# A change to a kernel

A Trainium2 kernel in Tile. Each change is traced through the code before it is run; then its result is given, and at the end why.

## The inputs

From the reference program:

~~~python
kernel_name = 'mk_conv_attn_hybrid_d2_conv_nchw128_f0ea8f'
~~~

The reference program's inputs, by name, type and shape:

~~~text
x: float32 [4, 128, 64, 64]
L0_conv_w_off: float32 [18, 128, 3, 3]
L0_conv_b_off: float32 [18]
L0_conv_w_mask: float32 [9, 128, 3, 3]
L0_conv_b_mask: float32 [9]
L0_conv_weight: float32 [128, 128, 3, 3]
L0_conv_bias: float32 [128]
L1_attn_rx_theta: float32 [8]
L1_attn_ry_theta: float32 [8]
L1_attn_w_comb: float32 [128, 128]
L1_attn_b_comb: float32 [128]
L1_attn_w1: float32 [512, 8]
L1_attn_b1: float32 [512]
L1_attn_w2: float32 [128, 512]
L1_attn_b2: float32 [128]
L1_attn_g1: float32 [128]
L1_attn_beta1: float32 [128]
L1_attn_g2: float32 [128]
L1_attn_beta2: float32 [128]
L1_ffn_router_w: float32 [128, 8]
L1_ffn_router_b: float32 [8]
L1_ffn_expert_w: float32 [8, 128, 128]
L1_ffn_expert_b: float32 [8, 128]
~~~

## The kernel

This version passes the check below. Parts that the changes do not touch are left out, as marked.

~~~python
import math
from contextlib import ExitStack
import concourse.bass as bass
import concourse.tile as tile
from concourse import mybir
from concourse.masks import make_identity
from concourse._compat import with_exitstack
F32 = mybir.dt.float32
I32 = mybir.dt.int32
F32R = mybir.dt.float32r
AF = mybir.ActivationFunctionType
ALU = mybir.AluOpType
# ... lines 13 to 18 left out
DRAM = bass.MemoryType.DRAM
P = 128
C = 128
HH = 64
WW = 64
NPOS = HH * WW
NBLK = NPOS // P
CH = 512
NCH = NPOS // CH
KK = 9
HEADS = 16
HD = 8
NGRP = 4
# ... lines 32 to 36 left out
ROUND = 12582912.0
LAG = 2
LOTS = ([range(8)], [range(8)], [range(4), range(4, 8)], [[c] for c in range(8)])
# ... lines 40 to 62 stand in the diff
        self.deferred.append((when, emit))
    def flush(self, until=None):
        while self.deferred:
            due = min(self.deferred, key=lambda d: d[0])
            if until is not None and due[0] > until:
                return
            self.deferred.remove(due)
            due[1]()
    def add(self, name, gen, rank, first=False):
        job = dict(name=name, gen=gen, rank=rank, late=not first, ready=self.now, need=None)
        if self._next(job):
            self.queue.append(job)
            self._sort()
    def _sort(self):
        self.queue.sort(key=lambda j: (j["rank"], j["late"]))
    def _next(self, job):
        job["need"] = next(job["gen"], None)
        return job["need"] is not None
    def _run(self, job):
        pe, dve, lat, hold, _ = job["need"]
# ... lines 83 to 89 stand in the diff
        if pe and hold is not None:
            self.bank = end
            self.lock = job if hold else None
        job["ready"] = end + lat if lat >= 0.0 and (pe or lat) else self.now
        self.floor = 0.0
        if not self._next(job):
            self.queue.remove(job)
        job["ready"] = max(job["ready"], self.floor)
    def _fits(self, job, backlog):
        pe, dve, lat, hold, after = job["need"]
        if max(job["ready"], after) > self.now + 0.3:
            return False
        if (dve or not pe) and self.dve - self.now > backlog:
            return False
        return not pe or hold is None or not (
# ... lines 105 to 124 stand in the diff
                j["rank"] = rank
        self._sort()
    def has(self, name):
        return any(j["name"] == name for j in self.queue)
    def force(self, name):
        def begin(job):
            pe, dve, lat, hold, after = job["need"]
            return max(self.now, job["ready"], after, self.dve - 2.0, self.bank if pe else 0.0)
        jobs = [j for j in self.queue if j["name"] == name]
        if self.lock in jobs:
            jobs = [j for j in jobs if j is self.lock or not j["need"][0]]
        elif self.lock is not None:
            jobs = [self.lock]
        job = min(jobs, key=begin)
        self.now = begin(job)
        self.credit = 0.0
        self.flush(self.now)
        self._run(job)
    def gathered(self):
        self.pool = max(self.pool, self.now + 0.3) + 3.9
        return self.pool + 2.8
# ... lines 146 to 151 stand in the diff
            left = [j for j in self.queue if name is None or j["name"] == name]
            if not left:
                return
            job = left[0] if left[0]["need"][3] is None else self.lock or left[0]
            self._run(job)
FREE = -1.0
def need(pe=0.0, dve=0.0, lat=0.0, hold=False, after=0.0):
    return pe, dve, lat, hold, after
def ve(n, ops=1):
    return ops * (0.17 + n / 960.0)
MM256 = 0.44
MM128 = 0.23
def tr(n):
# ... lines 165 to 188 left out
):
    nc = tc.nc
    NB = x.shape[0]
    xf = x.rearrange("b c h w -> b c (h w)")
    of = out.rearrange("b c h w -> b c (h w)")
    cpool = ctx.enter_context(tc.tile_pool(name="const", bufs=1))
    big = ctx.enter_context(tc.tile_pool(name="big", bufs=1))
    work = ctx.enter_context(tc.tile_pool(name="work", bufs=2))
    dram = ctx.enter_context(tc.tile_pool(name="table", bufs=1, space=DRAM))
    ps_s = ctx.enter_context(tc.tile_pool(name="ps_s", bufs=3, space=PSUM))
    ps_a = ctx.enter_context(tc.tile_pool(name="ps_a", bufs=1, space=PSUM))
    ps_m = ctx.enter_context(tc.tile_pool(name="ps_m", bufs=1, space=PSUM))
    beside = Beside()
# ... lines 202 to 208 left out
            return ps_s.tile([P, 2, 512], F32, tag="sc", name=name)[:, 0, :]
        return ps_m.tile([P, 512], F32, tag="misc", name=name)
# ... lines 211 to 227 left out
    def load(ap, shape, name, late=False):
        t = cpool.tile(shape, F32, name=name)
        fill(t, ap, late)
        return t
# ... lines 232 to 235 left out
    gm = load(gmean, [P, P], "gm")
    NTAB = 2
    tabs = [dram.tile([TW * TW + 1, 2 * C], F32, name=f"tab{i}") for i in range(NTAB)]
    def borders(tab, queue):
        zero = work.tile([P, 4, 4, P], F32, tag="st", name="zero", bufs=NST)
# ... lines 241 to 243 left out
        queue.dma_start(out=tab[TW * TW :], in_=zero[:1, 0])
        for s in (0, TW - 2):
            queue.dma_start(out=tv[s : s + 2].rearrange("y x c -> x y c"), in_=zero)
            queue.dma_start(out=tv[2 : TW - 2, s : s + 2, :], in_=zero[: TW - 4])
    borders(tabs[0], nc.scalar)
    wom_sb = cpool.tile([P, KK, 32], F32, name="wom_sb")
    nc.vector.memset(wom_sb, 0.0)
    nc.scalar.dma_start(out=wom_sb[:, :, :27], in_=wom)
    bom_sb = cpool.tile([P, 1], F32, name="bom_sb")
# ... lines 253 to 259 stand in the diff
    ry_sb = load_bc(ry, HD, "ry_sb", True)
    wcomb_sb = load(wcomb, [P, C], "wcomb_sb", True)
    b1_sb = load(b1, [P, FFN // P], "b1_sb", True)
    w2_sb = load(w2, [P, FFN // P, C], "w2_sb", True)
# ... lines 264 to 271 left out
    ew_sb = load(ew, [P, NE, C], "ew_sb", True)
    eb_sb = load(eb, [NE, C], "eb_sb", True)
    w1_4 = work.tile([32, FFN], F32, tag="f2", name="w1_4", bufs=NF2)
    for i in range(4):
        fill(w1_4[HD * i : HD * (i + 1), :], w1, True)
    is_lo = cpool.tile([32, 1], F32, name="is_lo")
    is_hi = cpool.tile([32, 1], F32, name="is_hi")
    pick = ident[:32, :32].rearrange("p (r l d) -> p l r d", l=2, d=HD)
    w1_h = work.tile([32, FFN], F32R, tag="f2", name="w1_h", bufs=NF2)
# ... lines 281 to 287 left out
        yield need(dve=2 * cost)
        for part in (PI2_A, PI2_B):
            nc.vector.scalar_tensor_tensor(a, n, -part, a, ALU.mult, ALU.add)
        yield need(dve=3 * cost)
        nc.vector.tensor_scalar(n, a, -1.0, -math.pi / 2.0, ALU.mult, ALU.add)
        nc.vector.scalar_tensor_tensor(a, a, -math.pi / 2.0, n, ALU.add, ALU.max)
        yield need(dve=2 * cost)
        nc.vector.tensor_tensor(n, a, a, ALU.mult)
        nc.vector.tensor_scalar(r, n, -SIN[-1], None, ALU.mult)
        yield need(dve=(len(SIN) - 1) * cost)
        for c in SIN[-2::-1]:
            nc.vector.scalar_tensor_tensor(r, r, -c, n, ALU.add, ALU.mult)
        yield need(dve=cost)
        nc.vector.scalar_tensor_tensor(dst, r, -1.0, a, ALU.add, ALU.mult)
    def rsqrt(dst, var, eps, n, tag):
        t = work.tile([P, n], F32, tag=tag, name=tag)
        nc.vector.tensor_scalar(t, var, eps, None, ALU.add)
        beside.later(
# ... lines 306 to 308 left out
    cry = cpool.tile([P, HD], F32, name="cry")
    cry_n = cpool.tile([P, HD], F32, name="cry_n")
    cry_r = cpool.tile([P, HD], F32, name="cry_r")
# ... lines 312 to 318 left out
        for _ in cosine(cry, ry_sb, cry_n, cry_r, 0.0):
            pass
    NFX = 1
# ... lines 322 to 337 stand in the diff
    rdd = parked([HEADS, HD, CH // HD], "rdd", NB)
# ... lines 339 to 348 stand in the diff
            yield need(dve=ve(512))
            nc.vector.bn_stats(st[:, i, :], xc[:, 512 * i : 512 * (i + 1)])
        yield need(dve=0.3, lat=0.3)
        mv = work.tile([P, 2], F32, tag="gn_mv", name=f"gn_mv{b}")
        nc.vector.bn_aggr(mv, st)
        yield need(pe=0.31, dve=0.4, lat=0.3)
# ... lines 355 to 361 left out
        yield need(pe=0.31, dve=0.2, lat=0.2)
        pv = misc(f"gn_pv{b}")
        nc.tensor.matmul(pv[:, 0:1], lhsT=gm, rhs=d, start=True, stop=True)
        rs = work.tile([P, 1], F32, tag="gn_rs", name=f"gn_rs{b}")
# ... lines 366 to 372 stand in the diff
        for ch in range(NBLK // 8):
            yield need(dve=ve(1024), lat=0.3)
            part = xc[:, 1024 * ch : 1024 * (ch + 1)]
            nc.vector.tensor_scalar(part, part, mg, rs, ALU.subtract, ALU.mult)
            if b == 0 and ch == 3:
                tok = spare(f"tok{b}_{ch}").rearrange("p (i c) -> p i c", c=C)[:, :8]
            else:
                tok = work.tile([P, 3, 4 * C], F32, tag="v", name=f"tok{b}_{ch}", bufs=NV)
                tok = tok.rearrange("p k (q c) -> p (k q) c", c=C)[:, :8]
            for i in range(0, 8, 4):
                yield need(pe=tr(4), dve=ve(512), lat=FREE)
# ... lines 384 to 392 left out
            def put(ch=ch, tok=tok):
                for par in range(2):
                    for k in range(2):
                        y0 = 16 * ch + par + 2 - k
                        queue = nc.scalar if b == 0 and par == 1 and ch < 3 else nc.sync
                        queue.dma_start(
                            out=tv[y0 : y0 + 15 : 2, 2 : 2 + WW, k].rearrange("y x c -> x y c"),
                            in_=tok[WW * par : WW * (par + 1)],
                        )
            beside.later(beside.dve, put)
    def offsets(b, xn, idx, wt, rest):
        xn3 = xn.rearrange("p (h w) -> p h w", w=WW)
        HB = NBLK // 2
        def temp(name, n, half):
            return work.tile([P, HB, n], F32, tag="p2", name=f"{name}{b}_{half}", bufs=NP2)
        def products(half, got):
            for n, k in enumerate((4, 0, 1, 2, 3, 5, 6, 7, 8)):
                for top in range(0, 8, 4):
# ... lines 411 to 416 left out
                    for c in range(4):
                        r0 = 32 * half + 8 * c
# ... lines 419 to 426 left out
            oc = work.tile([P, 512], F32, tag="p2", name=f"oc{b}_{half}", bufs=NP2)
            nc.vector.tensor_scalar(oc, po, bom_sb, None, ALU.add)
            yield need(pe=tr(4), dve=ve(432), lat=0.2)
            om = temp("om", 27, half)
            got.append(om)
            pt = misc(f"oc_ps{b}_{half}")
# ... lines 433 to 438 left out
                pt.rearrange("p (i c k) -> p i c k", c=4, k=32)[:, :, :, :27],
            )
        def rows_and_weights(half, om):
# ... lines 442 to 450 stand in the diff
            nc.vector.tensor_scalar(fl, p, ROUND, None, ALU.add)
            nc.vector.tensor_scalar(fl, fl, ROUND, None, ALU.subtract)
            nc.vector.tensor_tensor(up, fl, p, ALU.is_gt)
# ... lines 454 to 464 left out
            nc.vector.tensor_tensor(idx[:, blk, :], ix, of_axis(fl, 1), ALU.add)
            yield need(dve=ve(288))
            nc.vector.tensor_scalar(up, p, -1.0, 1.0, ALU.mult, ALU.add)
            for dy in range(2):
                yield need(dve=ve(144, 3), lat=0.2)
                nc.vector.tensor_tensor(ix, of_axis(p if dy else up, 0), mk, ALU.mult)
                for dx in range(2):
                    nc.vector.tensor_tensor(
                        wt[:, blk, :, 2 * dx + dy], ix, of_axis(p if dx else up, 1), ALU.mult
                    )
        got = []
# ... lines 476 to 479 left out
    def deform(b, tab, idx, wt, rest):
# ... lines 481 to 484 left out
        issued = 0
        def early(n):
            return b == 0 and n < 3 * 12
        def gather(last):
            nonlocal issued
            while issued < len(units) and issued <= last + (4 if early(issued) else 2):
                n = issued
                issued += 1
                _, kg, j = units[n]
# ... lines 494 to 504 left out
        sent = 0.0
        moved = []
        gather(-1)
        for n, (ch, kg, j) in enumerate(units):
# ... lines 509 to 514 left out
            v, landed = ahead.pop(0)
# ... lines 516 to 525 left out
            if b == 0 and ch < 2:
                if n % 12 == 0:
                    while len(summed) < ch:
                        yield need(lat=0.5)
                    sT = big.tile([P, KK, CH], F32, tag="xs", name=f"sT_first{ch}")
                yield need(pe=tr(3), lat=FREE, hold=True)
                pt = misc(f"sT_ps{j}_{kg}")
                for k in range(3):
                    nc.tensor.transpose(pt[:, P * k : P * (k + 1)], v[:, k, :C], ident)
                def move(sT=sT, kg=kg, i=j % 4, pt=pt):
                    nc.vector.tensor_copy(
                        sT[:, 3 * kg : 3 * kg + 3, P * i : P * (i + 1)],
                        pt[:, : 3 * P].rearrange("p (k c) -> p k c", c=P),
                    )
                moved.append(move)
                beside.later(beside.now + 0.8, lambda n=n: gather(n))
                if n % 12 == 11:
                    yield need(pe=0.01, dve=ve(384))
                    moved.pop()()
                    featuring.append(True)
                    beside.add("prepare", convolved(b, ch, sT), 0.5, True)
                    if ch == 0:
                        yield from rest
                continue
# ... lines 550 to 556 stand in the diff
                    in_=v[:, k, :C].rearrange("p (c i) -> p c i", i=32),
                )
            beside.later(beside.dve, lambda n=n: gather(n))
            if j % 4 < 3:
                continue
            while kg == 0 and len(featuring) > 1:
                yield need(lat=1.0)
            def put(ch=ch, kg=kg, tr9=tr9):
                for o in range(4):
                    nc.sync.dma_start(
                        out=smd[ch % 2][:, 3 * kg : 3 * kg + 3, :, o].rearrange(
                            "i k c n -> i (k c) n"
                        ),
                        in_=tr9[32 * o : 32 * (o + 1), :3].rearrange("p k c j t -> p (k c) (j t)"),
                    )
            sent = beside.dve
            beside.later(sent, put)
            if kg == 2:
                while len(summed) < ch if b == 0 else featuring:
                    yield need(lat=1.0)
                featuring.append(True)
                beside.later(
# ... lines 579 to 583 left out
    def convolved(b, ch, sT=None):
# ... lines 585 to 590 left out
        def get(kg):
            for c in range(4):
                nc.sync.dma_start(
                    out=sT[32 * c : 32 * (c + 1), 3 * kg : 3 * kg + 3],
                    in_=smd[ch % 2][:, 3 * kg : 3 * kg + 3, c].rearrange("i k o n -> i k (o n)"),
                )
# ... lines 597 to 622 left out
        yield need(pe=tr(4), dve=ve(512))
# ... lines 624 to 632 left out
    def layer_norm_stats(src, mean, rstd, tag):
        mv = work.tile([P, 4, 2], F32, tag=f"{tag}_mv", name=f"{tag}_mv")
        for i in range(4):
            if i % 2 == 0:
                yield need(dve=2 * (ve(128) + 0.15))
            st = work.tile([P, 6], F32, tag=f"{tag}_st", name=f"{tag}_st", bufs=4)
            nc.vector.bn_stats(st, src[:, i, :])
            nc.vector.bn_aggr(mv[:, i, :], st)
        yield need(dve=0.2, lat=0.2)
# ... lines 642 to 649 left out
    def features(b, ch, x2, mean, rstd):
        yield from layer_norm_stats(x2, mean, rstd, "lt")
        def temp(name, shape=(P, 4 * C), dt=F32):
            return work.tile(list(shape), dt, tag="p2", name=f"{name}{b}_{ch}", bufs=NP2)
        fx, f4 = fxs[ch % NFX]
        xt, a, n, r = temp("xt"), temp("ra"), temp("rn"), temp("rr")
        yield need(dve=ve(128, 4))
        normalized(xt.rearrange("p (i c) -> p i c", c=C), x2, mean, rstd)
        beside.later(
            beside.dve,
            lambda: nc.sync.dma_start(out=xtd[b][ch].rearrange("p i c -> p (i c)"), in_=xt),
        )
        yield need(dve=ve(512, 2))
        a8 = a.rearrange("p (h d) -> p h d", d=HD)
        x8 = xt.rearrange("p (h d) -> p h d", d=HD)
        nc.vector.tensor_tensor(a8, x8, rx_sb[:, None, :].to_broadcast([P, 64, HD]), ALU.add)
        yield from cosine(a, a, n, r, ve(512))
        c8 = a.rearrange("p (j h d) -> p j h d", j=4, d=HD)
        q8 = n.rearrange("p (j h d) -> p j h d", j=4, d=HD)
        yield need(dve=ve(64, 7))
        nc.vector.tensor_tensor(q8[:, :, :, 0], c8[:, :, :, 1], c8[:, :, :, 2], ALU.mult)
        for d in range(3, HD):
            nc.vector.tensor_tensor(q8[:, :, :, 0], q8[:, :, :, 0], c8[:, :, :, d], ALU.mult)
        yield need(dve=ve(64, 7), lat=0.2)
        nc.vector.tensor_tensor(q8[:, :, :, 1], c8[:, :, :, 0], c8[:, :, :, 1], ALU.mult)
        for d in range(2, HD):
            nc.vector.tensor_tensor(q8[:, :, :, d], q8[:, :, :, d - 1], c8[:, :, :, d], ALU.mult)
# ... lines 677 to 683 stand in the diff
        for i in range(4):
            nc.tensor.transpose(pt[:, P * i : P * (i + 1)], n[:, P * i : P * (i + 1)], ident)
        hi, lo = temp("hiT"), temp("loT")
        nc.vector.tensor_copy(hi.bitcast(F32R), pt)
        nc.vector.tensor_tensor(lo.bitcast(F32R), pt, hi, ALU.subtract)
        def put(part, fT):
            kd = kTd[b % 2][ch].rearrange("(h l r d) n -> l r h d n", l=2, r=2, d=HD)
            qd = qTd[b % 2][ch].rearrange("(h r l d) n -> l r h d n", l=2, r=2, d=HD)
            for rep in range(2):
                nc.sync.dma_start(out=kd[part, rep], in_=fT)
                nc.sync.dma_start(out=qd[part, rep], in_=fT)
        beside.later(beside.dve - ve(512), lambda: put(0, hi))
        beside.later(beside.dve, lambda: put(1, lo))
        prepared[b, ch] = beside.dve + 9.0
        featuring.pop(0)
    def prepare(b):
        xs = big.tile([P, KK, CH], F32, tag="xs", name=f"xc{b}")
# ... lines 701 to 708 left out
        yield need(lat=8.0)
        got = []
# ... lines 711 to 723 left out
    def temp2(name, shape=(P, 4, C)):
        return work.tile(list(shape), F32, tag="f2", name=name, bufs=NF2)
    def transposed(src, tag, got):
        yield need(pe=tr(4), dve=ve(512), lat=0.2)
# ... lines 728 to 730 left out
        t = temp2(f"{tag}T", (P, 512))
        nc.vector.tensor_copy(t, pt)
        got.append(t)
    def attention_out(b, ch, r, aT, a4):
        yield need(dve=ve(512))
        nc.vector.tensor_tensor(r, r, bc4(b_comb), ALU.add)
        yield need(dve=ve(512), lat=0.2)
        nc.vector.tensor_tensor(aT, aT, a4.rearrange("p i c -> p (i c)"), ALU.mult)
        for i in range(4):
            if i % 2 == 0:
                yield need(pe=2 * MM128, dve=ve(512) if i else 0.0, lat=0.0 if i else FREE, hold=not i)
            if i == 0:
                po = misc(f"ao_ps{b}_{ch}")
            by_columns(
                po[:, C * i : C * (i + 1)], aT[:, P * i : P * (i + 1)], wcomb_sb, True, True
# ... lines 746 to 749 left out
        yield from layer_norm_stats(r, m, rs, "ln")
        yield need(dve=ve(128, 4))
        normalized(a4, r, m, rs)
# ... lines 753 to 759 stand in the diff
        zf = z3[0]
        yield need(dve=3 * ve(32))
        nc.vector.tensor_copy(zf, a4[:, :, :HD])
        yield from cosine(zf, *z3, ve(32))
        zx = work.tile([P, 4, 4, HD], F32, tag="zx", name=f"zx{b}_{ch}")
        yield need(dve=ve(32, 4), lat=0.2)
        nc.vector.tensor_tensor(zf, zf, cry[:, None, :].to_broadcast([P, 4, HD]), ALU.mult)
# ... lines 767 to 769 left out
        yield need(pe=tr(4), dve=ve(512), lat=0.2)
# ... lines 771 to 775 left out
        zT = work.tile([32, 512], F32R, tag="f2", name=f"zT{b}_{ch}", bufs=NF2)
        nc.vector.tensor_copy(zT, pz[:32, :])
        hT = []
        for f in range(FFN // P):
# ... lines 780 to 782 left out
            h = temp2(f"h{b}_{ch}_{f}", (P, 512))
            nc.vector.tensor_scalar(h, ph, b1_sb[:, f : f + 1], 0.0, ALU.add, ALU.max)
            hT.append(h)
        yield need(dve=ve(512))
        nc.vector.tensor_tensor(a4, a4, bc4(b2), ALU.add)
        for i in range(4):
            for f in range(FFN // P):
                if f % 2 == 0:
                    last = i == 3 and f == 2
                    yield need(pe=2 * MM128, dve=ve(512) if last else 0.0, lat=0.0 if last else FREE, hold=not last)
# ... lines 793 to 798 left out
        nc.vector.tensor_tensor(a4, a4, pf.rearrange("p (i c) -> p i c", c=C), ALU.add)
        m = work.tile([P, 4], F32, tag="ln_m", name=f"m2{b}_{ch}")
        rs = work.tile([P, 4], F32, tag="ln_r", name=f"r2{b}_{ch}")
        yield from layer_norm_stats(a4, m, rs, "ln")
        yield need(dve=ve(128, 4))
        normalized(a4, a4, m, rs)
# ... lines 805 to 810 stand in the diff
        m = work.tile([P, 4], F32, tag="ln_m", name=f"m3{b}_{ch}")
        rs = work.tile([P, 4], F32, tag="ln_r", name=f"r3{b}_{ch}")
        yield from layer_norm_stats(x4, m, rs, "ln")
        yield need(dve=ve(128, 4), lat=0.2)
        u = temp2(f"u{b}_{ch}")
        normalized(u, x4, m, rs)
        got = []
        yield from transposed(u, f"u{b}_{ch}", got)
        uT = got.pop()
# ... lines 820 to 826 left out
        yield need(pe=MM128, dve=ve(128), lat=0.2)
# ... lines 828 to 835 left out
        yield need(pe=tr(1), dve=ve(32, 3), lat=2.0)
# ... lines 837 to 858 left out
        yield need(dve=ve(32, 3), lat=0.2)
# ... lines 860 to 862 left out
        yield need(pe=tr(4), dve=ve(512), lat=0.2)
# ... lines 864 to 878 left out
        for i in range(4):
            ws = [temp2(f"eo{b}_{ch}_{i}_{hf}") for hf in range(2)]
            for hf in range(2):
                for part in range(2):
                    yield need(pe=MM256, dve=ve(512) if part else 0.0, lat=FREE, hold=not part)
                    if part == 0:
                        pe = misc(f"e_ps{b}_{ch}_{i}_{hf}")
                    e0 = 4 * hf + 2 * part
                    by_columns(
                        pe[:, 256 * part : 256 * (part + 1)], uT[:, P * i : P * (i + 1)],
# ... lines 889 to 900 left out
            nc.vector.tensor_tensor(x4[:, i, :], x4[:, i, :], w[:, 0, :], ALU.add)
        got = []
        yield from transposed(x4, f"y{b}_{ch}", got)
        y = got.pop()
        beside.later(
            beside.dve,
# ... lines 907 to 943 stand in the diff
            nc.sync.dma_start(out=partd[g][sc], in_=cu)
            storing.discard((g, sc))
        storing.add((g, sc))
# ... lines 947 to 973 stand in the diff
            room[0] -= 1
            emit()
        else:
            asking.append(emit)
    def returned():
        if asking:
# ... lines 980 to 1018 stand in the diff
        while done:
            yield from finish(*done.pop(0))
        active.pop()
    def load_keys(key, slot):
# ... lines 1023 to 1029 stand in the diff
    def load_queries(run):
        b, g, sc = runs[run][:3]
        if run not in queries and (b, sc) in prepared:
            q = work.tile([P, CH], F32R, tag="qT", name=f"qT{run}", bufs=3)
            nc.sync.dma_start(out=q.bitcast(F32), in_=qTd[b % 2][sc][P * g : P * (g + 1)])
            queries[run] = q
            landing[run] = beside.now + 4.0
    def scores(run, t):
        b, g = runs[run][:2]
        ps = [
            ps_s.tile([P, 2, 512], F32, tag="sc", name=f"sc{run}_{t}_{pr}") for pr in range(2)
        ]
        kT, qT = keys[b, g, t // 4][0], queries[run]
# ... lines 1043 to 1050 left out
        es = []
        for pr in range(2):
            e = work.tile([P, 2, 512], F32, tag="e", name=f"e{run}_{t}_{pr}", bufs=6)
            nc.scalar.activation(e, ps[pr], AF.Exp, scale=1.0 / math.sqrt(HD))
            es.append(e)
        return es
# ... lines 1057 to 1085 stand in the diff
            add_run(0, g, sc, new, kind)
        for sc in new:
            add_run(0, g, sc, [*had, *new], FIRST)
    for c in range(2):
        for g in range(NGRP):
# ... lines 1091 to 1094 left out
    opening = len(runs)
    for g in range(2, NGRP):
        extend(g, range(2), [2, 3], MORE)
    for sc in range(4):
# ... lines 1099 to 1112 stand in the diff
        ends.append(ends[-1] + len(r[3]))
    of_batch = {runs[i][0]: ends[i + 1] for i in range(len(runs))}
    touched = {}
# ... lines 1116 to 1123 stand in the diff
            continue
        if len(held) < NCH:
            slot, after = len(held), -1
        else:
            def idle(slot):
                ns = touched[held[slot]]
                coming = [m for m in ns if m >= n]
                return (-min(coming[0] - n, 60) if coming else -60), max(m for m in ns if m < n)
            slot = min(held, key=idle)
            after = idle(slot)[1]
        held[slot] = key
        loads.append((key, slot, after, n))
    def load_next(n, wanted=()):
        for load in loads[:8]:
            key, slot, after, _ = load
            if key[:1] + key[2:] not in prepared or prepared[key[0], key[2]] > beside.now:
                continue
            if any(l[1] == slot for l in loads[: loads.index(load)]):
                continue
            if n > after + (0 if key in wanted else 1):
                loads.remove(load)
                load_keys(key, slot)
    def at_hand(step, n):
# ... lines 1147 to 1154 stand in the diff
            load_next(n, wanted)
        load_queries(run)
        if missing() or run not in queries:
            return False
        early = b == 0 and run < opening + 40
        return not early or max([landing[run]] + [landing[k] for k in wanted]) <= beside.now
    es = []
    n = issued = begun = 0
    beside.rate = 1.0
    with tc.manual_schedule(engines={PE, DVE, SP, POOL}):
        alone.append(True)
        beside.add("prepare", prepare(0), 2)
        while (0, 0) not in prepared:
            beside.force("prepare")
        beside.flush()
        alone.clear()
# ... lines 1171 to 1176 stand in the diff
                    beside.force("prepare")
                else:
                    beside.now += beside.STEP
                    beside.flush(beside.now)
                continue
            run, t = steps[n]
            b, g, sc, ts, kind = runs[run]
            following = runs[run + 1] if run + 1 < len(runs) else None
            at = n - ends[run]
            streaming = run < opening
            for m in (n, n + 1):
                if m < issued and steps[m] in gives:
                    gives.remove(steps[m])
                    turn(es[m - n], *steps[m])
            beside.fills = 3 if run < 12 else 1
            if streaming:
                backlog = 1.5
            else:
                backlog = 0.4 if at >= len(ts) - 3 else 3.2
            if b + 1 < NB:
                share = (n - begun) / (of_batch[b] - 80 - begun)
                beside.rank("prepare", 2 if progress.get(b + 1, 0.0) > share else 0.5)
            beside.step(backlog)
            if issued <= n + LAG and issued < len(steps) and at_hand(issued, n):
                continue
            load_next(n)
            if t == ts[0]:
                if kind in (MORE, LAST):
                    if (g, sc) in storing:
                        beside.flush()
                    cu = work.tile([P, 512], F32, tag="cu", name=f"cu{run}", bufs=NCU)
                    nc.sync.dma_start(out=cu, in_=partd[g][sc])
# ... lines 1209 to 1219 stand in the diff
                    beside.drain("prepare")
                if at == 1:
# ... lines 1222 to 1234 stand in the diff
            if kind in (WHOLE, FIRST):
                cu = work.tile([P, 512], F32, tag="cu", name=f"cu{run}", bufs=NCU)
                nc.vector.tensor_copy(cu, acc)
            else:
                nc.vector.tensor_tensor(cu, cu, acc, ALU.add)
            if kind in (WHOLE, LAST):
# ... lines 1241 to 1243 left out
        alone.append(True)
        beside.drain()
def host_layout(i):
# ... lines 1247 to 1257 left out
    grid = np.stack([gy, gx], -1).reshape(NBLK, P, 18).transpose(1, 0, 2).astype(np.float32)
    ch = np.arange(C)
# ... lines 1260 to 1287 left out
def kernel(**inputs):
# ... lines 1289 to 1294 left out
    for name, t in host_layout(inputs).items():
        arrays[f"in_{name}_dram"] = t
        args.append(
            nc.dram_tensor(
# ... lines 1299 to 1302 left out
    args.append(nc.dram_tensor("out_0_dram", shape, F32, kind="ExternalOutput").ap())
# ... lines 1304 to 1307 left out
~~~

## The check

Each version is built for the chip and then run in the instruction-level simulator with its race detector on. The run must end, and the outputs must be finite and agree with the reference within bounds. A version can fail by a data race, a semaphore race, a deadlock, NaN or inf, wrong values, a read of memory that it has not written, or a refusal by the build. The simulator fills memory that was never written with NaN and refuses most reads of bytes that still belong to an earlier tile. Tile gives a tile its slot at its first write; tiles of one tag take their slots in the order in which the code first writes them, while other ready work may be reordered; a deadlock over slots is found when the kernel is built.

## Change 1, to the kernel above

~~~diff
--- before.py
+++ after.py
@@ -40,23 +40,28 @@
 NP2 = 7
 NV = 3
 NF2 = 11
-NST = 3
+NST = 2
+NET = 3
 NCU = 2
-QW = 12
+QW = HD + 1
 QG = 4 * QW
-QR = HEADS * QW + 24
+QR = HEADS * QW
+VS = 3 * QW
+VW = 4 * VS + 24
 PI2_A = 6.28125
 PI2_B = 2.0 * math.pi - PI2_A
 SIN = (-0.1666666596354223, 0.00833324210801853, -0.00019822735835019672, 2.6347445557912756e-06)
 class Beside:
     STEP = 1.82
-    RATE = 0.44
+    BASE = 1.45
+    RATE = 0.5
     LATE = 0.50
     def __init__(self):
         self.now = self.credit = self.dve = self.pool = self.bank = 0.0
         self.lock = None
         self.rate = self.RATE
         self.fills = 1
+        self.spent = 0.0
         self.queue = []
         self.deferred = []
     def later(self, when, emit):
@@ -83,7 +88,9 @@
         end = self.now
         if pe:
             end = self.now + 0.45 + pe
-            self.credit -= pe
+            self.spent += pe
+            if job["rank"] >= 0:
+                self.credit -= pe
         if dve:
             self.dve = max(self.dve, end + (0.2 if pe else 0.0)) + dve
             end = self.dve
@@ -105,20 +112,32 @@
             self.lock not in (None, job) or (self.lock is None and self.bank > self.now + 0.4)
         )
     def step(self, backlog):
-        self.now += self.STEP
+        self.now += max(self.STEP, self.BASE + self.spent)
+        self.spent = 0.0
         self.flush(self.now)
         self.credit = min(self.credit + self.rate, self.RATE)
         for fills, limit in ((False, min(0.8, backlog)), (True, backlog), (False, backlog)):
-            for _ in range(self.fills if fills else 8):
-                job = next(
-                    (j for j in self.queue
-                     if (j["need"][0] > 0) == fills and self._fits(j, limit)), None
-                )
-                if job is None or (
-                    fills and self.fills == 1 and self.credit - job["need"][0] < -self.LATE
-                ):
+            own = 0
+            for n in range(max(self.fills, 2) if fills else 8):
+                ready = [
+                    j for j in self.queue
+                    if (j["need"][0] > 0) == fills and self._fits(j, limit)
+                ]
+                if fills:
+                    ready = [
+                        j for j in ready
+                        if j["rank"] < 0
+                        and (n == 0 or self.waiting() > 2)
+                        or j["rank"] >= 0
+                        and own < self.fills
+                        and (self.fills > 1 or self.credit - j["need"][0] >= -self.LATE)
+                    ]
+                if not ready:
                     break
-                self._run(job)
+                own += ready[0]["rank"] >= 0
+                self._run(ready[0])
+    def waiting(self):
+        return sum(j["rank"] < 0 for j in self.queue)
     def rank(self, name, rank):
         for j in self.queue:
             if j["name"] == name:
@@ -146,6 +165,8 @@
     def powered(self):
         self.pool = max(self.pool, self.dve + 0.2) + 1.1
         self.floor = self.pool + 0.3
+    def pull(self, name):
+        self._run(next(j for j in self.queue if j["name"] == name))
     def drain(self, name=None):
         while True:
             self.flush()
@@ -253,7 +274,6 @@
     nc.vector.memset(bom_sb, 0.0)
     for c in range(4):
         nc.scalar.dma_start(out=bom_sb[32 * c : 32 * c + 27, :], in_=bom)
-    grid_sb = load(grid, [P, NBLK, 18], "grid_sb")
     wconv_sb = load(wconv, [P, KK, C], "wconv_sb", True)
     bconv_sb = load(bconv.rearrange("o c -> c o"), [P, 1], "bconv_sb", True)
     rx_sb = load_bc(rx, HD, "rx_sb", True)
@@ -322,16 +342,17 @@
     fxs = []
     for i in range(NFX):
         t = big.tile([P, 4, QR], F32, name=f"fx{i}")
-        nc.gpsimd.memset(t, 0.0)
-        h = t[:, :, : HEADS * QW].rearrange("p j (h d) -> p j h d", d=QW)
+        h = t.rearrange("p j (h d) -> p j h d", d=QW)
         nc.gpsimd.memset(h[:, :, :, HD : HD + 1], 1.0)
         fxs.append((t, h))
+    vt = big.tile([P, 4, VW], F32, name="vt")
+    nc.gpsimd.memset(vt, 0.0)
     def parked(shape, name, n=2):
         return [
             [dram.tile(shape, F32, name=f"{name}{i}_{c}") for c in range(NCH)] for i in range(n)
         ]
     x2d = parked([P, 4, C], "x2d", NB)
-    fqd = parked([NGRP, P, 4, QG + 24], "fqd")
+    fqd = parked([NGRP, P, 4, QG], "fqd")
     kTd = parked([P * NGRP, CH], "kTd")
     qTd = parked([P * NGRP, CH], "qTd")
     xtd = parked([P, 4, C], "xtd", NB)
@@ -339,10 +360,6 @@
     atd = parked([NGRP, P, CH], "atd", NB)
     partd = [[dram.tile([P, CH], F32, name=f"part{g}_{c}") for c in range(NCH)] for g in range(NGRP)]
     smd = [dram.tile([32, KK, 4, 4, P], F32, name=f"smd{i}") for i in range(2)]
-    etd = [
-        [[dram.tile([P, 4, 4 * P], F32, name=f"etd{g}_{i}_{kt}") for kt in range(4)] for i in range(2)]
-        for g in range(NGRP)
-    ]
     def group_norm(b, xc, got):
         st = work.tile([P, 8, 6], F32, tag="gn_st", name=f"gn_st{b}")
         for i in range(8):
@@ -366,7 +383,7 @@
         rsqrt(rs, pv[:, 0:1], 1e-5, 1, "gn_t")
         got.extend((mg, rs))
     def spare(name):
-        t = work.tile([P, 4, 4, P], F32, tag="et", name=name, bufs=2)
+        t = work.tile([P, 4, 4, P], F32, tag="et", name=name, bufs=NET)
         return t.rearrange("p r h x -> p (r h x)")
     def corner_table(b, xc, mg, rs, tab):
         tv = tab[: TW * TW].rearrange("(y x) (k c) -> y x k c", x=TW, c=C)
@@ -442,9 +459,11 @@
             blk = slice(HB * half, HB * (half + 1))
             yield need(dve=ve(288, 2))
             mk = temp("mk", KK, half)
+            gr = temp("gr", 18, half)
+            nc.sync.dma_start(out=gr, in_=grid[:, blk, :])
             nc.scalar.activation(mk, om[:, :, 18:27], AF.Exp, scale=-1.0)
             p = om[:, :, 0:18]
-            nc.vector.tensor_tensor(p, p, grid_sb[:, blk, :], ALU.add)
+            nc.vector.tensor_tensor(p, p, gr, ALU.add)
             nc.vector.tensor_scalar(p, p, LO, HI, ALU.max, ALU.min)
             yield need(dve=ve(288, 3))
             fl, up, ix = temp("fl", 18, half), temp("up", 18, half), temp("ix", KK, half)
@@ -550,7 +569,13 @@
             yield need(dve=ve(384))
             if j % 4 == 0:
                 beside.flush(sent)
-                tr9 = work.tile([P, 4, 4, 4, 32], F32, tag="st", name=f"tr{b}_{ch}_{kg}", bufs=NST)
+                if b == 0 and ch < 6 and kg:
+                    tr9 = spare(f"tr{b}_{ch}_{kg}")[:, : 12 * P].rearrange(
+                        "p (k c j t) -> p k c j t", c=4, j=4, t=32
+                    )
+                else:
+                    yield need(after=sent + 4.5)
+                    tr9 = work.tile([P, 3, 4, 4, 32], F32, tag="tr", name=f"tr{b}_{ch}_{kg}", bufs=1)
             for k in range(3):
                 nc.vector.transpose(
                     out=tr9[:, k, :, j % 4, :],
@@ -677,7 +702,7 @@
         beside.later(beside.dve, lambda: nc.gpsimd.tensor_copy(f4[:, :, :, :HD], q8))
         def put_values():
             for g in range(NGRP):
-                nc.sync.dma_start(out=fqd[b % 2][ch][g], in_=fx[:, :, QG * g : QG * (g + 1) + 24])
+                nc.sync.dma_start(out=fqd[b % 2][ch][g], in_=fx[:, :, QG * g : QG * (g + 1)])
         beside.later(beside.dve + 2.0, put_values)
         yield need(pe=tr(4), dve=ve(512, 2))
         pt = misc(f"fT_ps{b}_{ch}")
@@ -753,7 +778,7 @@
         yield need(dve=ve(512, 2), lat=0.2)
         nc.vector.tensor_tensor(a4, a4, bc4(g1), ALU.mult)
         nc.vector.tensor_tensor(a4, a4, bc4(beta1), ALU.add)
-    def feed_forward(b, ch, x4, a4):
+    def feed_forward(b, ch, got, a4):
         z3 = [
             work.tile([P, 4, HD], F32, tag=f"zf{k}", name=f"zf{k}{b}_{ch}") for k in range(3)
         ]
@@ -805,6 +830,10 @@
         yield need(dve=ve(512, 2))
         nc.vector.tensor_tensor(a4, a4, bc4(g2), ALU.mult)
         nc.vector.tensor_tensor(a4, a4, bc4(beta2), ALU.add)
+        x4 = temp2(f"x4_{b}_{ch}")
+        nc.sync.dma_start(out=x4, in_=x2d[b][ch])
+        got.append(x4)
+        yield need(lat=4.0)
         yield need(dve=ve(512))
         nc.vector.tensor_tensor(x4, x4, a4, ALU.add)
     def experts(b, ch, x4):
@@ -907,37 +936,54 @@
             lambda: nc.sync.dma_start(out=of[b, :, CH * ch : CH * (ch + 1)], in_=y),
         )
     def finish(b, ch):
-        x4 = temp2(f"x4_{b}_{ch}")
-        nc.sync.dma_start(out=x4, in_=x2d[b][ch])
-        rows = atd[b][ch].rearrange("g (h d) n -> (g h) d n", d=32)
-        aT = temp2(f"aT{b}_{ch}", (P, CH))
-        nc.sync.dma_start(out=aT, in_=rows[:, :HD])
-        rd = work.tile([P, CH // HD], F32, tag="rd", name=f"rd{b}_{ch}")
-        nc.sync.dma_start(out=rd, in_=rows[:, HD].rearrange("h (q n) -> h q n", q=HD))
-        r = temp2(f"r{b}_{ch}")
-        nc.sync.dma_start(out=r, in_=xtd[b][ch])
+        def rows(i, part):
+            of_heads = atd[b][i].rearrange("g (h d) n -> (g h) d n", d=32)
+            return of_heads[:, QW * part : QW * (part + 1)]
+        def channels(i, part):
+            t = temp2(f"aT{b}_{ch}_{i}", (P, CH))
+            nc.sync.dma_start(out=t, in_=rows(i, part)[:, :HD])
+            return t
+        others = givers[b].get(ch, [])
+        rds = temp2(f"rd{b}_{ch}", (P, HD, CH // HD))
+        for k, (i, part) in enumerate([(ch, 0), *others]):
+            nc.sync.dma_start(
+                out=rds[:, k], in_=rows(i, part)[:, HD].rearrange("h (q n) -> h q n", q=HD)
+            )
+        aT = channels(ch, 0)
         yield need(lat=4.0)
-        yield need(dve=0.6, lat=0.1)
+        yield need(dve=0.6 + ve(64, len(others)), lat=0.1)
+        rd = rds[:, 0]
+        for k in range(len(others)):
+            nc.vector.tensor_tensor(rd, rd, rds[:, k + 1], ALU.add)
         nc.vector.reciprocal(rd, rd)
         yield need(lat=3.5)
         nc.sync.dma_start(out=rdd[b][ch].rearrange("h q n -> (h q) n"), in_=rd)
-        yield need(lat=6.0)
+        for i, part in others:
+            other = channels(i, part)
+            yield need(lat=4.0)
+            yield need(dve=ve(512))
+            nc.vector.tensor_tensor(aT, aT, other, ALU.add)
+        r = temp2(f"r{b}_{ch}")
+        nc.sync.dma_start(out=r, in_=xtd[b][ch])
+        yield need(lat=6.0 if not others else 2.0)
         a4 = temp2(f"a4_{b}_{ch}")
         nc.sync.dma_start(
             out=a4.rearrange("p i c -> p (i c)"),
             in_=rdd[b][ch].rearrange("h q n -> h (q n)")[:, None, :].to_broadcast([HEADS, HD, CH]),
         )
         yield from attention_out(b, ch, r, aT, a4)
-        yield from feed_forward(b, ch, x4, a4)
-        yield from experts(b, ch, x4)
+        got = []
+        yield from feed_forward(b, ch, got, a4)
+        yield from experts(b, ch, got.pop())
     def park_context(b, g, sc, cu):
         def put():
             nc.sync.dma_start(out=atd[b][sc][g], in_=cu)
-            groups[b, sc] = groups.get((b, sc), 0) + 1
-            if groups[b, sc] == NGRP:
-                done.append((b, sc))
-                if len(active) < 2:
-                    beside.add("finish", finishing(), 1 + len(active))
+            for to in (sc, *gifts[b].get(sc, ())):
+                groups[b, to] = groups.get((b, to), 0) + 1
+                if groups[b, to] == NGRP * (1 + len(givers[b].get(to, ()))):
+                    done.append((b, to))
+                    if len(active) < 2:
+                        beside.add("finish", finishing(), 1 + len(active))
         beside.later(beside.dve, put)
     def park_sums(g, sc, cu):
         def put():
@@ -947,27 +993,32 @@
         beside.later(beside.dve, put)
     def turn(es, run, t):
         b, g, sc = runs[run][:3]
-        kt = t % 4
+        while len(unsent) >= NST:
+            beside.flush()
+            if len(unsent) >= NST:
+                beside.pull("turned")
+        unsent.append(run)
         st = work.tile([P, 4, 4, P], F32, tag="st", name=f"st{run}_{t}", bufs=NST)
         beside.dve = max(beside.dve, beside.now + 0.9)
         for pr in range(2):
             nc.vector.transpose(
                 out=st[:, :, 2 * pr : 2 * pr + 2, :].rearrange("p o h (q j) -> p o (h q) j", j=32),
-                in_=es[pr].rearrange("p h (q o i) -> p o (h q) i", o=4, i=32),
+                in_=es[pr].rearrange("p h (q i o) -> p o (h q) i", o=4, i=32),
             )
             beside.dve += ve(1024)
-        turned = etd[g][sc % 2][kt].rearrange("(o i) r x -> r i o x", i=32)
-        def put():
+        outstanding[run] += 1
+        def move():
+            unsent.remove(run)
+            e = work.tile([P, 4, 4, P], F32, tag="et", name=f"et{run}_{t}", bufs=NET)
             for r in range(4):
                 nc.sync.dma_start(
-                    out=turned[r], in_=st[32 * r : 32 * (r + 1)].rearrange("p o h x -> p o (h x)")
+                    out=e[:, r].rearrange("p h x -> p (h x)"),
+                    in_=st[32 * r : 32 * (r + 1)].rearrange("p o h x -> p (o h x)"),
                 )
-            turning.discard((g, sc % 2, kt))
-        turning.add((g, sc % 2, kt))
-        beside.later(beside.dve, put)
-    def turned_tile(run, kt):
-        return work.tile([P, 4, 4, P], F32, tag="et", name=f"et{run}_{kt}", bufs=2)
-    room = [2]
+            beside.add("turned", from_turned(run, t, e, beside.now + 6.0), -1)
+        beside.later(beside.dve, lambda: granted(move))
+    unsent = []
+    room = [NET]
     asking = []
     def granted(emit):
         if room[0]:
@@ -980,39 +1031,38 @@
             asking.pop(0)()
         else:
             room[0] += 1
-    def fetch(run, kt):
-        giver = takes[run]
-        g, par = runs[giver][1], runs[giver][2] % 2
-        if (g, par, kt) in turning:
-            beside.flush()
-        e = turned_tile(run, kt)
-        nc.sync.dma_start(
-            out=e.rearrange("p r h x -> p (r h x)"),
-            in_=etd[g][par][kt].rearrange("p r x -> p (r x)"),
+    def window(t, h, part):
+        at = VS * h + QW * (2 - part)
+        return vt[:, t, at : at + 32]
+    def values(run):
+        b, g, sc = runs[run][:3]
+        if run and outstanding[run - 1]:
+            beside.drain("turned")
+        valued.add(run)
+        beside.dve = max(beside.dve, beside.now) + ve(144)
+        nc.vector.tensor_copy(
+            vt[:, :, : 4 * VS].rearrange("p t (h x) -> p t h x", x=VS)[:, :, :, 2 * QW :],
+            keys[b, g, sc][1].rearrange("p t (h d) -> p t h d", d=QW),
         )
-        fetched[run, kt] = e, beside.now + 16.0
-    def from_turned(run, acc):
-        b, g, sc = runs[run][:3]
-        qf = keys[b, g, sc - 1][1]
-        for kt in range(4):
-            while (run, kt) not in fetched:
-                yield need(lat=1.0)
-            e, landed = fetched.pop((run, kt))
-            for half in range(2):
-                yield need(pe=MM256, hold=None, after=landed)
-                for t in (2 * half, 2 * half + 1):
-                    for h in range(4):
-                        nc.tensor.matmul(
-                            acc[32 * h : 32 * (h + 1), P * kt : P * (kt + 1)],
-                            lhsT=qf[:, t, QW * h : QW * h + 32],
-                            rhs=e[:, :, h, 32 * t : 32 * (t + 1)],
-                            start=False, stop=False,
-                        )
-            returned()
+    def from_turned(run, t, e, landed):
+        b, _, sc = runs[run][:3]
+        kt = t % 4
+        part = 1 + gifts[b][sc].index(t // 4)
+        for half in range(2):
+            yield need(pe=MM256, hold=None, after=landed)
+            for q in (2 * half, 2 * half + 1):
+                for h in range(4):
+                    nc.tensor.matmul(
+                        accs[run][32 * h : 32 * (h + 1), P * kt : P * (kt + 1)],
+                        lhsT=window(q, h, part),
+                        rhs=e[:, :, h, 32 * q : 32 * (q + 1)],
+                        start=False, stop=False,
+                    )
+        outstanding[run] -= 1
+        beside.later(beside.now + 0.9, returned)
     keys, queries = {}, {}
-    turning, storing = set(), set()
+    storing = set()
     landing = {}
-    fetched = {}
     groups, done, active = {}, [], []
     def finishing():
         active.append(True)
@@ -1023,7 +1073,7 @@
         b, g, c = key
         k = work.tile([P, CH], F32R, tag=f"kT{slot}", name=f"kT{b}_{g}_{c}", bufs=1)
         nc.sync.dma_start(out=k.bitcast(F32), in_=kTd[b % 2][c][P * g : P * (g + 1)])
-        q = work.tile([P, 4, QG + 24], F32, tag=f"qf{slot}", name=f"qf{b}_{g}_{c}", bufs=1)
+        q = work.tile([P, 4, QG], F32, tag=f"qf{slot}", name=f"qf{b}_{g}_{c}", bufs=1)
         nc.sync.dma_start(out=q, in_=fqd[b % 2][c][g])
         keys[key] = (k, q)
         landing[key] = beside.now + 8.0
@@ -1057,29 +1107,49 @@
     def context(acc, run, t, es):
         b, g, _, ts, _ = runs[run]
         qf = keys[b, g, t // 4][1]
+        flat = qf.rearrange("p t x -> p (t x)")
         for h in range(4):
+            first, width = QG * (t % 4) + QW * h, QW
+            lhsT = flat[:, first : first + QW]
+            if t == ts[0]:
+                width = 32
+                lhsT = window(t % 4, h, 0) if run in valued else flat[:, first : first + 32]
             nc.tensor.matmul(
-                acc[32 * h : 32 * (h + 1), :],
-                lhsT=qf[:, t % 4, QW * h : QW * h + 32],
+                acc[32 * h : 32 * h + width, :],
+                lhsT=lhsT,
                 rhs=es[h // 2][:, h % 2, :],
                 start=(t == ts[0]), stop=(t == ts[-1]),
             )
     WHOLE, FIRST, MORE, LAST = range(4)
     runs = []
-    gives, takes, made = set(), {}, {}
-    def add_run(b, g, sc, chunks, kind, take=False, give=False):
-        ts = [
-            4 * c + i for c in chunks for i in range(4)
-            if not (take and c == sc - 1) and not (give and c == sc + 1)
-        ]
-        if give:
-            length = len(ts) + 4
-            for i in range(4):
-                ts.insert((i + 1) * length // 5, 4 * sc + 4 + i)
-                gives.add((len(runs), 4 * sc + 4 + i))
-        if take:
-            takes[len(runs)] = made[b, g, sc - 1]
-        made[b, g, sc] = len(runs)
+    gives = set()
+    giving, valued, accs = set(), set(), {}
+    outstanding = {}
+    gifts = [{} for _ in range(NB)]
+    for b in range(NB):
+        for sc in range(4 if b == 0 else 0, NCH - 1):
+            gifts[b][sc] = tuple(range(sc + 1, min(sc + 3, NCH)))
+    givers = [
+        {
+            to: [(sc, 1 + got.index(to)) for sc, got in gifts[b].items() if to in got]
+            for to in range(NCH)
+        }
+        for b in range(NB)
+    ]
+    def add_run(b, g, sc, chunks, kind):
+        ts = [4 * c + i for c in chunks for i in range(4)]
+        if kind == WHOLE:
+            taken = [i for i, _ in givers[b][sc]]
+            given = [4 * c + i for c in gifts[b].get(sc, ()) for i in range(4)]
+            ts = [t for t in ts if t // 4 not in taken and t not in given]
+            ts.sort(key=lambda t: (t // 4 != sc, t))
+            length = len(ts) + len(given)
+            for k, t in enumerate(given):
+                ts.insert(1 + k * (length - 7) // len(given), t)
+                gives.add((len(runs), t))
+            if given:
+                giving.add(len(runs))
+        outstanding[len(runs)] = 0
         runs.append((b, g, sc, ts, kind))
     def extend(g, had, new, kind):
         for sc in had:
@@ -1099,14 +1169,14 @@
         add_run(0, NGRP - 1, sc, [4, 5], MORE)
     for g in (3, 0, 1, 2):
         for sc in range(4):
-            add_run(0, g, sc, range(6 if g == 3 else 4, 8), LAST, False, sc == 3 and g != 3)
+            add_run(0, g, sc, range(6 if g == 3 else 4, 8), LAST)
         for sc in range(4, 8):
-            add_run(0, g, sc, range(NCH), WHOLE, sc > 4 or g != 3, sc < 7)
+            add_run(0, g, sc, range(NCH), WHOLE)
     for b in range(1, NB):
         for part in LOTS[b]:
             for g in range(NGRP):
                 for sc in part:
-                    add_run(b, g, sc, range(NCH), WHOLE, sc > 0, sc < NCH - 1)
+                    add_run(b, g, sc, range(NCH), WHOLE)
     steps = [(run, t) for run, r in enumerate(runs) for t in r[3]]
     ends = [0]
     for r in runs:
@@ -1116,8 +1186,6 @@
     for n, (run, t) in enumerate(steps):
         b, g, sc = runs[run][:3]
         touched.setdefault((b, g, t // 4), []).append(n)
-        if run in takes and n in (ends[run], ends[run + 1] - 1):
-            touched.setdefault((b, g, sc - 1), []).append(n)
     loads, held = [], {}
     for n, key in sorted((n, k) for k, ns in touched.items() for n in ns):
         if key in held.values():
@@ -1147,8 +1215,6 @@
         run, t = steps[step]
         b, g, sc = runs[run][:3]
         wanted = [(b, g, t // 4)]
-        if run in takes and step == ends[run]:
-            wanted.append((b, g, sc - 1))
         def missing():
             return any(l[0] in wanted and l[3] <= step for l in loads)
         if missing():
@@ -1171,6 +1237,8 @@
         while n < len(steps):
             if issued < len(steps) and issued <= n + LAG and at_hand(issued, n):
                 es.append(scores(*steps[issued]))
+                if steps[issued][0] in giving and steps[issued][0] not in valued:
+                    values(steps[issued][0])
                 issued += 1
             elif issued <= n:
                 if beside.has("prepare"):
@@ -1209,11 +1277,12 @@
                 if run == opening:
                     beside.rate = beside.RATE
                 acc = ps_a.tile([P, 512], F32, tag="acc", name=f"acc{run}")
+                accs[run] = acc
                 if not beside.has("prepare") and b + 1 < NB and (b + 1, 0) not in prepared:
                     beside.rate = beside.RATE
                     begun = n
                     beside.add("prepare", prepare(b + 1), 2)
-            if at == len(ts) - 1:
+            if at == len(ts) - 1 and outstanding[run]:
                 beside.drain("turned")
             if following:
                 if following[0] != b and at == 0:
@@ -1222,13 +1291,8 @@
                     load_queries(run + 1)
                     if len(ts) <= 8 and run + 2 < len(runs):
                         load_queries(run + 2)
-                if run + 1 in takes and at == len(ts) - 5:
-                    for kt in range(4):
-                        granted(lambda r=run + 1, kt=kt: fetch(r, kt))
             context(acc, run, t, es.pop(0))
             n += 1
-            if at == 0 and run in takes:
-                beside.add("turned", from_turned(run, acc), -1)
             if at < len(ts) - 1:
                 continue
             beside.dve = max(beside.dve, beside.now + 1.9) + ve(512)
~~~

### Trace

1. Hunks in order.
- Constants: NST 3→2, NET=3, QW=9, QG=36, QR=144, VS=27, VW=132.
- `Beside`: `spent`, new `step`, `waiting`, `pull`; emission order only.
- `grid_sb` removed; `gr` (tag "p2", [128,16,18]) is loaded per half.
- `fx` loses its zero memset; new `vt` [128,4,132], zeroed; `fqd` width 36.
- `etd` removed; `spare` uses bufs=NET.
- `tr9` comes from `spare` or a new tag "tr", bufs=1.
- `put_values` width QG.
- `x4` load moves into `feed_forward`.
- `finish` sums givers' rows; `park_context` counts them.
- `turn`: new `in_` pattern, SBUF-to-SBUF DMA `st`→`e`; `values`, `window`, `from_turned` into `accs[run]`.
- `qf` width QG; `context` widths 32 or 9; `gifts`, `givers`, `add_run`; main loop hooks.

2. Is `fx` fully written without the memset? Per head, `f4[..., :HD]` gets `q8` and column 8 gets 1.0; 16×9=144=QR. `put_values` reads `QG*g : QG*(g+1)`, at most 144. Every byte has a writer.

3. Does the 32-wide `lhsT` overrun `qf`? `flat` has 4×36=144 columns; `first = 36*(t%4) + 9*h`. For non-valued runs `ts[0]` is the first tile of a chunk, t%4=0, so h=3 reads 27:59, all loaded features. Rows 9..31 of each quadrant get finite junk. Such runs give nothing, and `finish` reads only part 0 of them: chunks 0..3 of b=0 have no gifts, and sc=7 has none. Later steps read at most 108+27+9=144. In bounds.

4. `window`. `values` writes columns 27h+18..27h+26; all else stays zero. Part 0, h=0 reads 18:50: values at rows 0..8, zeros at 27..44, then head 1's values at columns 45..49, landing on rows 27..31. Part 1 reads 9:41: values on rows 9..17, zeros elsewhere. Part 2 reads 0:32: values on rows 18..26. h=3, part 0 reads 99:131, inside 132. `rows(i, part)` takes 9·part..9·part+8, never above row 26, so the junk is unread. In a giving run `ts.sort` puts chunk sc first and inserts start at index 1, so `ts[0]=4*sc` and `window(0,h,0)` is the right key tile. It starts all 32 rows with rows 9..26 at zero; `from_turned` then adds with `start=False`. The Trainium skill, PSUM page, says any matmul write sets the bits of its columns for the whole quadrant, so these add correctly.

5. Turn layout. `es[pr]` is [key p, head, 512 queries], query = 128q+4i+o under `(q i o)`. The 32×32 transpose gives `st[32r+i, o, h, q, j]` for key 32r+j. The DMA walks source p=i, then o, and fills destination partition 4i+o, 512 elements each. So `e[4i+o, r, h, 32q+j]` has query 128q+partition, and `rhs=e[:, :, h, 32q:32q+32]` has columns (r,j), key 32r+j. It pairs with `window(q,h,part)`, tile q of chunk sc. Element order agrees; both SBUF sides take partitions from dim 0.

6. Coverage. b=1, sc=2: taken [0,1], given chunks 3,4; 16 plain plus 8 given, length 24, insert at 1+k·17//8 = 1,3,5,7,9,11,13,15. b=0, sc=6: gift (7,), taken 4,5; `givers[0][7]` = [(5,2),(6,1)]. Each taken chunk has a giver part. `park_context` counts 4·(1+givers) before `finish` begins.

7. Does `accs[run]` exist and is the drain in time? The smallest insert is index 1; `turn` fires for m=n+1 at at=0, before `accs[run] = acc`, but the generator halts at its first `yield need(after=landed)` 6.0 later, and `move` is deferred. The last given step sits at most at length−7, so its turn precedes the drain. At `at == len(ts)-1`, `drain("turned")` flushes and runs jobs until none are queued; `returned` is deferred and flushed by the next pass, granting waiting moves. `room` is restored as long as the "et" holders return, so `outstanding` reaches 0 before the evacuation.

8. `vt` reuse across runs. `values(run)` is called on the first `scores` of a run, with `issued <= n + LAG`, so up to two steps before the previous run ends. It drains "turned" if `outstanding[run-1]`. By then all turns of run−1 are emitted (index ≤ length−7), and `window(...,0)` was used at its at=0. `keys[b,g,sc]` is loaded since `at_hand` wanted t//4=sc. Tile orders the write after the reads. One hazard: `drain` runs with `hold=None`, using `left[0]` directly, so the PSUM lock is not disturbed.

9. Slots of "et", three. For `tr9`, `spare` takes this tag outside `room` under `b == 0 and ch < 6 and kg`. Turning begins at b=0, sc=4 WHOLE runs, whose steps need chunks 6,7 prepared; the LAST runs of g=3 before them use chunks 6,7. All spare `tr9` are emitted before. Chunks 0,1 `continue` earlier. Each spare `tr9` is released by `put`, emitted by `beside.flush(sent)` before the next allocation. No cycle from these lines.

10. Tag "tr", bufs=1: `flush(sent)` emits the previous `put` before the new tile's first transpose; the four `put` DMAs on SP wait on earlier DVE work and on earlier DMAs that read `smd`. `tr9[..., :3]` fits the 3-wide shape. Closed by `beside.flush(sent)`.

11. Tag "st", two slots. `unsent` caps emitted-but-unmoved tiles at 2; a new `st` is written only after an older `move` is emitted. `pull("turned")` needs a queued job: after `flush()`, all `returned` have run, so unsent ≥2 means room 0 with three jobs queued. Could `pull` run a job before `accs[run]`? At at=0 only one turn of the run exists. The `zero` tile shares "st"; its allocation for `tabs[1]` is in lines left out.

12. `move` on SP waits for an "et" slot, freed by PE matmuls of `from_turned` already emitted before `returned`. Those wait on earlier work: the DMAs into `e` and the DVE copy into `vt`. Program order holds on the PE, DVE, SP and Pool queues.

13. Tags "f2" (11) and "p2" (7). `finish` holds `rds`, `aT`, `other`, `r`, `a4`; `x4` is now taken later, lowering the peak in `feed_forward`. Two finishes may be active; `rds` dies after the `rdd` store. `rds[:, k]` unwritten slices are never read. `gr` adds one "p2" tile: oc, om, mk, gr, fl, up, ix is 7 for one half, with oc and gr dead early; how halves overlap is in lines left out.

14. Space per partition. "st" −8192, "et" +8192, "tr" +6144, `vt` +2112; `grid_sb` −2304, `fx` 3456→2304 (−1152), `qf` 8×(1152−576)=−4608, `rd` −512. Net −320 bytes. No growth.

15. Legality. Matmul outputs of 9 partitions start at 0/32/64/96. `rd` adds use two SBUF inputs from partition 0. `values` is a strided 4-D copy. The `rdd` store follows `reciprocal` by tile dependency; the `a4` load follows it through the DRAM tile.

16. Weighing. No certain fault follows. Possible ones, in order: a slot deadlock on "p2" or "f2" under the altered schedule, then a builder refusal of the 32→128 partition DMA. The riskiest access is `from_turned` adding into `accs[run]`, closed by `if at == len(ts) - 1 and outstanding[run]: beside.drain("turned")` and the 32-wide start. The forecast is a pass.

Verdict before the run: it passes the check (chance of passing: 62 in 100).

### Result

The version passed the check. It also gave the right result on a Trainium2 chip.

## Why change 1 passed

A near version deadlocked:

~~~text
DeadlockException: Deadlock detected!
Tile h1_7_2_66237 (needed by I-66238, InstTensorScalarPtr from kernel.py::809) is waiting for a slot of tag 'f2' of pool 'work' (bufs=11); all of that tag's slots are held by a4_1_6_63509, a4_1_7_65117, h1_6_0_65855, h1_6_1_65898, h1_6_2_65928, h1_6_3_65959, h1_7_0_66158, h1_7_1_66178, x4_1_6_63507, x4_1_7_65089, zT1_7_66131.
Tile h_ps1_7_3_66273 (needed by I-66274, InstMatmult from kernel.py::807) is waiting for a slot of tag 'misc' of pool 'ps_m' (bufs=1); all of that tag's slots are held by h_ps1_7_2_66235.
If the tiles on a line above must be live at the same time, raise bufs= for their tag or give some of them another tag.
[cut]
~~~

From that version to this one (the hunks that bear on the fault; 4 others are left out):

~~~diff
--- before.py
+++ after.py
@@ -779,5 +779,5 @@
         nc.vector.tensor_tensor(a4, a4, bc4(g1), ALU.mult)
         nc.vector.tensor_tensor(a4, a4, bc4(beta1), ALU.add)
-    def feed_forward(b, ch, x4, a4):
+    def feed_forward(b, ch, got, a4):
         z3 = [
             work.tile([P, 4, HD], F32, tag=f"zf{k}", name=f"zf{k}{b}_{ch}") for k in range(3)
@@ -831,4 +831,8 @@
         nc.vector.tensor_tensor(a4, a4, bc4(g2), ALU.mult)
         nc.vector.tensor_tensor(a4, a4, bc4(beta2), ALU.add)
+        x4 = temp2(f"x4_{b}_{ch}")
+        nc.sync.dma_start(out=x4, in_=x2d[b][ch])
+        got.append(x4)
+        yield need(lat=4.0)
         yield need(dve=ve(512))
         nc.vector.tensor_tensor(x4, x4, a4, ALU.add)
@@ -962,6 +966,4 @@
         r = temp2(f"r{b}_{ch}")
         nc.sync.dma_start(out=r, in_=xtd[b][ch])
-        x4 = temp2(f"x4_{b}_{ch}")
-        nc.sync.dma_start(out=x4, in_=x2d[b][ch])
         yield need(lat=6.0 if not others else 2.0)
         a4 = temp2(f"a4_{b}_{ch}")
@@ -971,6 +973,7 @@
         )
         yield from attention_out(b, ch, r, aT, a4)
-        yield from feed_forward(b, ch, x4, a4)
-        yield from experts(b, ch, x4)
+        got = []
+        yield from feed_forward(b, ch, got, a4)
+        yield from experts(b, ch, got.pop())
     def park_context(b, g, sc, cu):
         def put():
~~~

The tightest place is tag "f2" with `NF2 = 11` while two `finish` generators run (`if len(active) < 2`). The rule is a slot count, from the code and the message: a tile waits for a slot of its tag, and a deadlock follows when every holder is released only after that tile is written.

The near version loaded `x4` in `finish`, before `attention_out`, so it stayed live through `feed_forward`. The message lists eleven holders: chunk 6 has `a4`, `x4` and four `h` tiles (6); chunk 7 has `a4`, `x4`, `zT` and two `h` tiles (5). `h1_7_2_66237` needs a twelfth. It is written from `h_ps1_7_2_66235`, which holds the one "misc" slot, and `h_ps1_7_3_66273` waits on that. Chunk 6 likely needs "misc" for `pf` before its `h` tiles are freed; the message is cut there.

The passing version writes `x4 = temp2(f"x4_{b}_{ch}")` after the last `h` read.

The original kernel also loaded `x4` early with eleven slots. No printed line guards it; its different `Beside.step` order likely never overlapped two finishes this way (not run).

The trace in hindsight. Step 13 decided it: "`x4` is now taken later, lowering the peak in `feed_forward`". It gave no count; without the two `x4` tiles the reported state peaks at 10 of 11.

Step 11's claim "At at=0 only one turn of the run exists" holds: every giving run has a `length` of 24 or more against at most 8 given steps, so its inserts are at least two apart (b=1, sc=5: 16 + 8 = 24, first inserts at 1 and 3), and `turn` reaches only position 1 at at=0. The run contradicts no step.

Steps 11 and 13 rested on left-out lines (`zero` for `tabs[1]`, overlap of halves on "p2"); step 5 assumed the DMA's element order. The pass and the chip result settle both slot doubts and the 32→128 partition DMA.

To carry over. When a change alters how interleaved generators overlap and they share a pool tag, add up the live tiles of both at their joint peak against `bufs`, including tiles loaded early and read late. Check also whether the waiting tile's source holds a one-slot PSUM tag that the other generator needs.
